# A change to a kernel

A Trainium2 kernel in raw Bass. Each change is traced through the code before it is run; then its result is given, and at the end why.

## The inputs

From the reference program:

~~~python
kernel_name = 'mk_adaln_ffn_d1_seqx_r4_a46738'
_drawn_inputs = setup_inputs
def setup_inputs(seed: int=0):
    np.random.seed(seed)
    _w = jnp.asarray
    def _rec_inputs():
        import jax
        import jax.numpy as jnp
        _rk = jax.random.key(seed)
        x = -7.109e-05 + 0.9999 * jax.random.normal(jax.random.fold_in(_rk, 1), (32, 64, 512), jnp.float32)
        _lenS = 64 - jax.random.randint(jax.random.fold_in(_rk, 7), (32,), 0, max(1, 64 // 4) + 1, jnp.int32)
        _lenS2 = 64 - jax.random.randint(jax.random.fold_in(_rk, 8), (32,), 0, max(1, 64 // 4) + 1, jnp.int32)
        itok_B_1_198 = jax.random.randint(jax.random.fold_in(_rk, 11), (32,), 1, 199, jnp.int32)
        return (x, itok_B_1_198)
    x, itok_B_1_198 = _rec_inputs()
    def _L0_cond_setup():
        import jax, jax.numpy as jnp
        import numpy as np
        B, C, T = (128, 64, 512)
        S, D = (200, 64)
        key = jax.random.key(seed)
        k1, k2, k3 = jax.random.split(key, 3)
        x = jax.random.normal(k1, (B, C, T), dtype=jnp.float32)
        conditions = jax.random.randint(k2, (B,), 0, S, dtype=jnp.int64)
        weights = jax.random.normal(k3, (S, C, D), dtype=jnp.float32) / jnp.sqrt(jnp.float32(C))
        return {'x': x, 'conditions': conditions, 'weights': weights}
    _L0_cond_all = _L0_cond_setup()
    _L0_cond_in = {k: v for k, v in _L0_cond_all.items() if k in ('weights',)}
    del _L0_cond_all
    def _L0_ffn_setup():
        import jax, jax.numpy as jnp
        import numpy as np
        B, S, D = (4, 512, 512)
        E, F, K = (8, 256, 2)
        SF = 256
        EPS = 1e-06
        def _rmsnorm(x, w, eps=EPS):
            var = jnp.mean(x * x, axis=-1, keepdims=True)
            return x * jax.lax.rsqrt(var + eps) * w
        key = jax.random.key(seed)
        ks = jax.random.split(key, 9)
        g = lambda k, shape, scale: jax.random.normal(k, shape, jnp.float32) * scale
        return {'x': g(ks[0], (B, S, D), 1.0), 'rms_weight': jnp.ones((D,), jnp.float32), 'router_w': g(ks[1], (D, E), 0.02), 'w_gate': g(ks[2], (E, D, F), 0.02), 'w_up': g(ks[3], (E, D, F), 0.02), 'w_down': g(ks[4], (E, F, D), 0.02), 'sw_gate': g(ks[5], (D, SF), 0.02), 'sw_up': g(ks[6], (D, SF), 0.02), 'sw_down': g(ks[7], (SF, D), 0.02)}
    _L0_ffn_all = _L0_ffn_setup()
    _L0_ffn_in = {k: v for k, v in _L0_ffn_all.items() if k in ('rms_weight', 'router_w', 'w_gate', 'w_up', 'w_down', 'sw_gate', 'sw_up', 'sw_down')}
    del _L0_ffn_all
    return {'x': x, 'itok_B_1_198': itok_B_1_198, 'L0_cond_weights': _L0_cond_in['weights'], 'L0_ffn_rms_weight': _L0_ffn_in['rms_weight'], 'L0_ffn_router_w': _L0_ffn_in['router_w'], 'L0_ffn_w_gate': _L0_ffn_in['w_gate'], 'L0_ffn_w_up': _L0_ffn_in['w_up'], 'L0_ffn_w_down': _L0_ffn_in['w_down'], 'L0_ffn_sw_gate': _L0_ffn_in['sw_gate'], 'L0_ffn_sw_up': _L0_ffn_in['sw_up'], 'L0_ffn_sw_down': _L0_ffn_in['sw_down']}
def setup_inputs(seed=0):
    import zlib
    import numpy as np
    out = dict(_drawn_inputs(seed))
    spreads = {'L0_ffn_rms_weight': (1.0, 0.6)}
    factors = {}
    for name, (base, spread) in spreads.items():
        noise = np.random.default_rng([zlib.crc32(name.encode()), seed]).standard_normal(out[name].shape)
        drawn = base * np.exp(spread * noise) if base else spread * noise
        out[name] = jnp.asarray(drawn.astype(out[name].dtype))
    for name, factor in factors.items():
        out[name] = (out[name] * factor).astype(out[name].dtype)
    return out
~~~

## The kernel

This version passes the check below. Parts that the changes do not touch are left out, as marked.

~~~python
from contextlib import ExitStack
import concourse.bass as bass
from concourse import mybir
from concourse.bass import IndirectOffsetOnAxis
ALU = mybir.AluOpType
ACT = mybir.ActivationFunctionType
F32 = mybir.dt.float32
F16 = mybir.dt.float16
I32 = mybir.dt.int32
U32 = mybir.dt.uint32
AX = mybir.AxisListType
P = 128
EPS = 1e-6
H_SHIFT = 11
W_SHIFT = 14
A_SHIFT = 14
EXPONENT = 0x7F800000
RSQRT_SEED = 0x5F3759DF
TINY = 1e-30
HUGE = 1e36
PARTS = ((0, 0), (0, 1), (1, 0))
def adaln_moe_kernel(nc, x, cond, cond_w, rms_w, router_w, w_gate, w_up, w_down, s_gate, s_up, s_down, out):
    B, C, D = x.shape
    S = cond_w.shape[0]
    E, F = w_gate.shape[0], w_gate.shape[2]
    TOP = 2
    NE = E + 1
    NT = B * C // P
    PB = P // C
    ST = 3
    NP = NT // 2
    DC, FC = D // P, F // P
    GU, DN = DC * 2 * F, FC * D
    WE = GU + DN
    NR = TOP * NT + E - 1
    SA = NT // 2
    R0, R1 = SA, SA + NR
    N = NT + NR
    UNROLLED = R0 + 2
    COMBINE_LAG = 4
    assert SA == NP and E == NP and (R1 - 1 - UNROLLED) % 2 == 0
    x_rows = x.rearrange("b c t -> (b c) t")
    out_rows = out.rearrange("b c t -> (b c) t")
    cond_rows = cond_w.rearrange("s c d -> (s c) d")
    h_rows = nc.dram_tensor("h_rows", (NT * P, D), F32).ap()
    odd_T = nc.dram_tensor("odd_T", (NP * P, 2 * D), F16).ap()
    y_routed = nc.dram_tensor("y_routed", (NR * P, D), F32).ap()
    base = nc.dram_tensor("base", (NP * P, D), F32).ap()
    with ExitStack() as ctx:
        def sb(name, shape, dt=F32):
            return ctx.enter_context(nc.sbuf_tensor(name, shape, dt))
        def psum(name):
            return ctx.enter_context(nc.psum_tensor(name, [P, D], F32))
        def sem(name):
            return ctx.enter_context(nc.semaphore(name))
        W_all = sb("W", [P, NE * 2 * WE + NP // 2 * D * 2], F16)
        W = W_all[:, 0:NE * 2 * WE].rearrange("p (e l w) -> p e l w", e=NE, l=2)
        Wf = W_all[:, :].bitcast(F32)
        x_odd = Wf[:, (NE - 2) * WE:(NE - 2) * WE + NP * D].rearrange("p (i d) -> p i d", d=D)
        x_even = Wf[:, (NE - 2) * WE + NP * D:(NE - 2) * WE + NT * D].rearrange("p (i d) -> p i d", d=D)
        y_mine = Wf[:, WE:WE + TOP * NT * D].rearrange("p (n k d) -> p n k d", n=NT, k=TOP)
        y_last = Wf[:, WE + TOP * NT * D:WE + (TOP * NT + NP) * D].rearrange("p (j d) -> p j d", d=D)
        stage = sb("stage", [P, ST, WE])
        h = sb("h", [P, 4, D])
        one_hot_row = h[:, :, :].rearrange("p s d -> p (s d)").bitcast(F16).rearrange("p (m s) -> p m s", s=P)
        sums_early = stage[:, 0:2, :].rearrange("p s w -> p (s w)").rearrange("p (j k d) -> p j k d", k=2, d=D)
        sums_late = h[:, :, :].rearrange("p (j k) d -> p j k d", k=2)
        JE = 2 * WE // (2 * D)
        oddT = sb("oddT", [P, 2, D], F16)
        rows = sb("rows", [P, 2, D])
        rowsT = sb("rowsT", [P, 2, 2, D], F16)
        a = sb("a", [P, 2, F])
        a_scaled = sb("a_scaled", [P, 2, F])
        silu = sb("silu", [P, 2, F])
        aT = sb("aT", [P, 2, 2, F], F16)
        y = sb("y", [P, 2, D])
        cw = sb("cw", [P, NT, C])
# ... lines 78 to 114 left out
        top = sb("top", [P, TOP, NT])
        tsum = sb("tsum", [P, NT])
        sel = sb("sel", [P, NT, E], F16)
        before = sb("before", [P, P], F16)
# ... lines 119 to 147 left out
        pG = [psum("pG0"), psum("pG1")]
        pY = [psum("pY0"), psum("pY1")]
        pH = [psum("pH0"), psum("pH1")]
        pT = [psum("pT0"), psum("pT1")]
        pC = [pG[1], pY[1], pT[0], pT[1]]
        pLogits = pH[0][:, 0:2 * E]
        pRank = pY[1][:, 0:NT * E]
        pCount = pY[1][:, NT * E:NT * E + E]
        pRows = pY[1][:, 0:NR]
        small_loaded = sem("small_loaded")
        x_loaded = [sem(f"x_loaded{g}") for g in range(3)]
# ... lines 159 to 182 left out
        wscale_ready = sem("wscale_ready")
        gu_hi_ready = sem("gu_hi_ready")
        dn_hi_ready = sem("dn_hi_ready")
        gu_lo_ready = sem("gu_lo_ready")
        dn_scaled = sem("dn_scaled")
        dn_lo_ready = sem("dn_lo_ready")
        exp_in = sem("exp_in")
        exp_out = sem("exp_out")
        sel_ready = sem("sel_ready")
        rank_ready = sem("rank_ready")
        rank_taken = sem("rank_taken")
        places_ready = sem("places_ready")
        steps_marked = sem("steps_marked")
        step_hots_ready = sem("step_hots_ready")
        row_hots_ready = sem("row_hots_ready")
        inverse_ready = sem("inverse_ready")
        rows_table = sem("rows_table")
        step_tables = sem("step_tables")
        rows_loaded = [sem("rows_loaded0"), sem("rows_loaded1")]
        gathered = [sem("gathered0"), sem("gathered1")]
        rowsT_ready = sem("rowsT_ready")
        rhi_ready = sem("rhi_ready")
        rlo_ready = sem("rlo_ready")
        gu_ready = sem("gu_ready")
        silu_ready = sem("silu_ready")
        a_ready = sem("a_ready")
        row_scales = sem("row_scales")
        as_ready = sem("as_ready")
        aT_ready = sem("aT_ready")
        ahi_ready = sem("ahi_ready")
        alo_ready = sem("alo_ready")
        down_ready = sem("down_ready")
        y_ready = sem("y_ready")
        y_stored = [sem("y_stored0"), sem("y_stored1")]
        sums_loaded = sem("sums_loaded")
        y_gathered = [sem(f"y_gathered{n}") for n in range(NT)]
        c_part = sem("c_part")
        c_done = sem("c_done")
        out_written = sem("out_written")
        block = ctx.enter_context(nc.Block())
        def stored(eng, t):
            eng.wait_ge(y_stored[t % 2], 16 * (t // 2 + 1))
        def tile_of(n):
            return n + 1 - 2 * (n % 2)
        def over_rows(ap, width):
            return ap.rearrange("p (m o) -> p m o", o=1).to_broadcast([P, ap.shape[-1], width])
        def over_choices(ap, width):
            return ap.rearrange("p (o s) -> p o s", o=1).to_broadcast([P, TOP * NT, width])
        def gu_chunk(part, c):
            return part.rearrange("p (m c f) -> p c m f", m=2, c=DC)[:, c]
        @block.sync
        def _(sp):
            sp.dma_start(cond_i[:, :], cond.rearrange("(a b) -> a b", a=1).to_broadcast([P, B])).then_inc(small_loaded, 16)
            sp.dma_start(rms[:, :], rms_w.rearrange("(p c) -> p c", c=DC)).then_inc(small_loaded, 16)
            sp.dma_start(router_raw[:, :, :], router_w.rearrange("(p c) e -> p c e", c=DC)).then_inc(small_loaded, 16)
            x_pairs = x_rows.rearrange("(j k p) t -> p j k t", k=2, p=P)
            out_pairs = out_rows.rearrange("(j k p) t -> p j k t", k=2, p=P)
            base_tiles = base.rearrange("(j p) t -> p j t", p=P)
            def load_x(g, lo, hi):
                sp.dma_start(x_even[:, lo:hi, :], x_pairs[:, lo:hi, 0, :]).then_inc(x_loaded[g], 16)
                sp.dma_start(x_odd[:, lo:hi, :], x_pairs[:, lo:hi, 1, :]).then_inc(x_loaded[g], 16)
            def load_expert(n, gate, up, down):
                s = n % ST
                sp.dma_start(stage[:, s, 0:DC * F], gate.rearrange("(p c) f -> p (c f)", c=DC)).then_inc(stage_loaded[s], 16)
                sp.dma_start(stage[:, s, DC * F:GU], up.rearrange("(p c) f -> p (c f)", c=DC)).then_inc(stage_loaded[s], 16)
                sp.dma_start(stage[:, s, GU:WE], down.rearrange("(p c) d -> p (c d)", c=FC)).then_inc(stage_loaded[s], 16)
# ... lines 249 to 255 left out
            def store_h(b, m, f):
                s = 2 * (m % 2)
                sp.wait_ge(h_ready, 2 * b + 2)
                if f:
                    sp.wait_ge(h_stored, 16 * b)
                sp.dma_start(h_rows[bass.ds(b * 2 * P, 2 * P), :].rearrange("(i p) t -> p i t", p=P),
                             h[:, s:s + 2, :]).then_inc(h_stored, 16)
            def next_weights(b):
                sp.wait_ge(gu_lo_ready, b + 1)
                sp.wait_ge(dn_lo_ready, b + 1)
                e = b + ST - 1
                load_expert(b + ST, w_gate[e], w_up[e], w_down[e])
            def store_y(t, k):
                sp.wait_ge(y_ready, t + 1)
                dst = base[t * P:(t + 1) * P, :] if isinstance(t, int) and t < R0 else y_routed[bass.ds((t - R0) * P, P), :]
                sp.dma_start(dst, y[:, k, :]).then_inc(y_stored[k], 16)
            for b in range(NP):
                store_h(b, b % 2, b)
                if b >= 3:
                    store_y(b - 3, (b - 3) % 2)
                sp.wait_ge(odd_lo_ready, b + 1)
                sp.dma_start(odd_T[b * P:(b + 1) * P, :], oddT[:, :, :].rearrange("p l d -> p (l d)")).then_inc(odd_stored, 16)
                if b + ST < NE:
                    next_weights(b)
            for t in range(NP - 3, NP):
                store_y(t, t % 2)
            def load_rows(t):
                sp.wait_ge(gu_ready, t - 1)
                sp.dma_start(rowsT[:, t % 2, :, :].rearrange("p l d -> p (l d)"),
                             odd_T[(t - R1) * P:(t - R1 + 1) * P, :]).then_inc(rows_loaded[t % 2], 16)
            sp.wait_ge(gu_lo_ready, NE)
            sp.wait_ge(dn_lo_ready, NE)
            sp.wait_ge(inverse_ready, 1)
            stored(sp, NP - 2)
            stored(sp, NP - 1)
            with sp.Fori(0, JE) as j:
                store_y(2 * j + R0, 0)
                sp.dma_start(sums_early[:, bass.ds(j, 1), 0, :], x_pairs[:, bass.ds(j, 1), 1, :]).then_inc(sums_loaded, 16)
                store_y(2 * j + (R0 + 1), 1)
                sp.dma_start(sums_early[:, bass.ds(j, 1), 1, :], base_tiles[:, bass.ds(j, 1), :]).then_inc(sums_loaded, 16)
            for j in range(JE, NP):
                store_y(2 * j + R0, 0)
                sp.dma_start(sums_late[:, j - JE, 0, :], x_pairs[:, j, 1, :]).then_inc(sums_loaded, 16)
                store_y(2 * j + R0 + 1, 1)
                sp.dma_start(sums_late[:, j - JE, 1, :], base_tiles[:, j, :]).then_inc(sums_loaded, 16)
            with sp.Fori(R0 // 2 + NP, (R1 - 5) // 2) as g:
                for k in range(2):
                    store_y(2 * g + k, k)
            sp.wait_ge(odd_stored, 16 * NP)
            for t in range(R1 - 5, N - 3):
                if t < R1:
                    store_y(t, t % 2)
                if t + 3 >= R1:
                    load_rows(t + 3)
            def store_out(n):
                sp.wait_ge(c_done, n + 1)
                j, k = n // 2, n % 2
                src = sums_early[:, j, k, :] if j < JE else sums_late[:, j - JE, k, :]
                sp.dma_start(out_pairs[:, j, 1 - k, :], src).then_inc(out_written, 16)
            for n in range(NT):
                store_out(n)
            sp.wait_ge(out_written, 16 * NT)
        @block.gpsimd
        def _(pool):
            g_ = nc.gpsimd
            small = dict(allow_small_or_imprecise_dtypes=True)
            g_.memset(ident[:, :], 0.0).then_inc(pool_done, 1)
            g_.memset(before[:, :], 1.0).then_inc(pool_done, 1)
            g_.memset(bd[:, :, :], 0.0).then_inc(pool_done, 1)
            for b in range(PB):
                pool.wait_ge(pool_done, 3 + b)
                g_.iota(row_in_c[b * C:(b + 1) * C, :], [[0, 1]], base=0, channel_multiplier=1, **small).then_inc(pool_done, 1)
            pool.wait_ge(small_loaded, 48)
            pool.wait_ge(pool_done, 3 + PB)
            g_.tensor_scalar(cond_f[:, :], cond_i[:, :], 0.0, S - 1.0, ALU.max, ALU.min).then_inc(pool_done, 1)
            pool.wait_ge(pool_done, 4 + PB)
            for b in range(PB):
                if b:
                    pool.wait_ge(idx_ready, b)
                part = slice(b * C, (b + 1) * C)
                mine = cond_f[part, :].rearrange("p (i b) -> p b i", b=PB)[:, b, :]
                g_.tensor_scalar(cond_idx[part, :], mine, float(C), row_in_c[part, 0:1],
                                 ALU.mult, ALU.add).then_inc(idx_ready, 1)
            pool.wait_ge(idx_ready, PB)
            def gather_cond(g):
                for i in range(2 * g, 2 * g + 2):
                    g_.indirect_dma_start(out=cw[:, i, :], out_offset=None, in_=cond_rows,
                                          in_offset=IndirectOffsetOnAxis(ap=cond_idx[:, i:i + 1], axis=0)
                                          ).then_inc(cw_loaded[g], 16)
# ... lines 345 to 350 left out
            def reduce_max(n, k):
                pool.wait_ge(wmax_ready, n + 1)
                pool.wait_ge(dmax_ready, n + 1)
                g_.partition_all_reduce(gmx[:, k, :], mx[:, k, :], P, bass.bass_isa.ReduceOp.max).then_inc(wgmax_ready, 1)
            def down_low(n, k, f):
                e = n
                pool.wait_ge(wscale_ready, n + 1)
                g_.tensor_scalar(down_scaled[:, :], stage[:, n % ST, GU:WE], scl[:, k, 1:2], None, ALU.mult).then_inc(dn_scaled, 1)
                pool.wait_ge(dn_hi_ready, n + 1)
                pool.wait_ge(dn_scaled, n + 1)
                g_.tensor_tensor(W[:, e, 1, GU:WE], down_scaled[:, :], W[:, e, 0, GU:WE], ALU.subtract).then_inc(dn_lo_ready, 1)
            pool.wait_ge(small_reduced, 1)
            g_.partition_all_reduce(small_gmax[:, :], small_max[:, :], P, bass.bass_isa.ReduceOp.max).then_inc(small_ready, 1)
            reduce_max(0, 0)
            g_.affine_select(out=before[:, :], in_=before[:, :], compare_op=ALU.is_gt, fill=0.0,
                             base=0, pattern=[[1, P]], channel_multiplier=-1).then_inc(const_ready, 1)
            g_.memset(ones[:, :], 1.0).then_inc(const_ready, 1)
            g_.iota(iota_row[:, :], [[1, P]], base=0, channel_multiplier=0, **small).then_inc(const_ready, 1)
            g_.iota(iota_step[:, :], [[1, NR]], base=0, channel_multiplier=0, **small).then_inc(const_ready, 1)
            g_.iota(iota_tile[:, :], [[1, NR]], base=0, channel_multiplier=0, **small).then_inc(const_ready, 1)
            g_.iota(iota_e[:, :], [[1, E]], base=0, channel_multiplier=0, **small).then_inc(const_ready, 1)
            g_.iota(token[:, :], [[P, NT]], base=0, channel_multiplier=1, **small).then_inc(const_ready, 1)
# ... lines 373 to 381 left out
            for k in range(TOP):
                mine = one_hot_step[:, k * NT:(k + 1) * NT, :]
                g_.tensor_tensor(mine, mine, over_rows(token[:, :], NR), ALU.mult).then_inc(step_hots_ready, 1)
            pool.wait_ge(rows_table, 1)
            pool.wait_ge(h_stored, 16 * NP)
            for t in range(R0, R1):
                if t >= R0 + 2:
                    pool.wait_ge(rowsT_ready, t - R0 - 1)
                g_.indirect_dma_start(out=rows[:, t % 2, :], out_offset=None, in_=h_rows,
                                      in_offset=IndirectOffsetOnAxis(ap=step_rows[:, t:t + 1], axis=0)
                                      ).then_inc(gathered[t % 2], 16)
            pool.wait_ge(down_ready, R1)
            for t in (R1 - 2, R1 - 1):
                stored(pool, t)
# ... lines 396 to 402 left out
        def _(dve):
            v = nc.vector
            links = [0]
            def link(ins):
                links[0] += 1
                ins.then_inc(dve_step, 1)
                dve.wait_ge(dve_step, links[0])
# ... lines 410 to 416 left out
            def split_router():
                dve.wait_ge(small_ready, 1)
                link(v.tensor_scalar(router_pw2[:, :], small_gmax[:, 1:2], TINY, HUGE, ALU.max, ALU.min))
                link(v.tensor_scalar(router_pw2[:, :].bitcast(U32), router_pw2[:, :].bitcast(U32), EXPONENT, None, ALU.bitwise_and))
                v.tensor_scalar(router_unscale[:, :], router_pw2[:, :], float(2.0 ** -(W_SHIFT + H_SHIFT)), None, ALU.mult)
                link(v.reciprocal(router_scl[:, :], router_pw2[:, :]))
                link(v.tensor_scalar(router_scl[:, :], router_scl[:, :], float(2 ** W_SHIFT), None, ALU.mult))
                link(v.tensor_scalar(router16[:, 0], router[:, :, :], router_scl[:, 0:1], None, ALU.mult))
                v.scalar_tensor_tensor(router16[:, 1], router[:, :, :], router_scl[:, 0:1], router16[:, 0],
                                       ALU.mult, ALU.subtract).then_inc(router_ready, 1)
            def weight_scale(n, k, e):
                dve.wait_ge(wgmax_ready, n + 1)
                v.tensor_scalar(mxc[:, 1:2], gmx[:, k, 1:2], TINY, HUGE, ALU.max, ALU.min)
                link(v.tensor_scalar(mxc[:, 0:1], gmx[:, k, 0:1], small_gmax[:, 0:1], TINY, ALU.mult, ALU.max))
                link(v.tensor_scalar(mxc[:, 0:1], mxc[:, 0:1], HUGE, None, ALU.min))
                link(v.tensor_scalar(pw2[:, :].bitcast(U32), mxc[:, :].bitcast(U32), EXPONENT, None, ALU.bitwise_and))
                v.tensor_scalar(unscale[:, 0, bass.ds(e, 1)], pw2[:, 0:1], float(2.0 ** -(W_SHIFT + H_SHIFT)), None, ALU.mult)
                v.tensor_scalar(unscale[:, 1, bass.ds(e, 1)], pw2[:, 1:2], float(2.0 ** -W_SHIFT), None, ALU.mult)
                link(v.reciprocal(inv2[:, :], pw2[:, :]))
                link(v.tensor_scalar(scl[:, k, :], inv2[:, :], float(2 ** W_SHIFT), None, ALU.mult))
                v.tensor_scalar(row_scl[:, k, :], rms[:, :], scl[:, k, 0:1], None, ALU.mult).then_inc(wscale_ready, 1)
            def down_max(n, k):
                dve.wait_ge(stage_loaded[n % ST], 48 * (n // ST + 1))
                if n >= 2:
                    dve.wait_ge(wgmax_ready, n - 1)
                v.tensor_reduce(mx[:, k, 1:2], stage[:, n % ST, GU:WE], AX.X, ALU.max, apply_absolute_value=True).then_inc(dmax_ready, 1)
            def gate_up_low(n, k, e, b=None):
                dve.wait_ge(wscale_ready, n + 1)
                for c in range(DC):
                    if b is not None:
                        norm_factors(b, (5 + c,))
                    dve.wait_ge(gu_hi_ready, DC * n + c + 1)
                    ins = v.scalar_tensor_tensor(gu_chunk(W[:, e, 1, 0:GU], c), gu_chunk(stage[:, n % ST, 0:GU], c),
                                                 row_scl[:, k, c:c + 1], gu_chunk(W[:, e, 0, 0:GU], c),
                                                 ALU.mult, ALU.subtract)
                ins.then_inc(gu_lo_ready, 1)
# ... lines 453 to 473 left out
            def odd_low(b):
                dve.wait_ge(odd_hi_ready, b + 1)
                v.tensor_tensor(oddT[:, 1, :], pH[1][:, :], oddT[:, 0, :], ALU.subtract).then_inc(odd_lo_ready, 1)
            def diagonal(i, k):
                for b in range(PB):
                    part = slice(b * C, (b + 1) * C)
                    v.tensor_copy(bd[part, k, b * C:(b + 1) * C], cw[part, i, :]).then_inc(bd_ready, 1)
            def diagonals(b, m):
                for j in range(2):
                    dve.wait_ge(cond_done, 2 * b + j + 1)
                    diagonal(2 * b + 4 + j, 2 * m + j)
            def rows_low(t, k, bank):
                dve.wait_ge(rhi_ready, t + 1)
                v.tensor_tensor(rowsT[:, k, 1, :], pH[bank][:, :], rowsT[:, k, 0, :], ALU.subtract).then_inc(rlo_ready, 1)
            def gated(t, k, f, bank):
                dve.wait_ge(silu_ready, t + 1)
                if f >= 2:
                    dve.wait_ge(as_ready, t - 1)
                one = bass.ds(t, 1)
                v.scalar_tensor_tensor(a[:, k, :], pG[bank][:, F:2 * F], step_unscale[:, 0, one], silu[:, k, :],
                                       ALU.mult, ALU.mult).then_inc(a_ready, 1)
                dve.wait_ge(a_ready, t + 1)
                v.tensor_reduce(amax[:, k:k + 1], a[:, k, :], AX.X, ALU.max, apply_absolute_value=True).then_inc(row_scales, 1)
                dve.wait_ge(row_scales, 4 * t + 1)
                v.tensor_scalar(q[:, one], amax[:, k:k + 1], TINY, float(2.0 ** -A_SHIFT), ALU.max, ALU.mult).then_inc(row_scales, 1)
                dve.wait_ge(row_scales, 4 * t + 2)
                v.reciprocal(r[:, one], q[:, one]).then_inc(row_scales, 1)
                v.tensor_tensor(y_scale[:, one], q[:, one], step_unscale[:, 1, one], ALU.mult).then_inc(row_scales, 1)
            def a_low(t, k, source):
                dve.wait_ge(ahi_ready, t + 1)
                v.tensor_tensor(aT[:, k, 1, :], source[:, 0:F], aT[:, k, 0, :], ALU.subtract).then_inc(alo_ready, 1)
            def take_base(t, k, f):
                dve.wait_ge(down_ready, t + 1)
                dve.wait_ge(row_scales, 4 * t + 4)
                if f >= 2:
                    dve.wait_ge(y_stored[k], 16 * (t // 2) if isinstance(t, int) else 8 * (t - k))
                v.scalar_tensor_tensor(y[:, k, :], pY[0][:, :], y_scale[:, bass.ds(t, 1)], x_even[:, t, :],
                                       ALU.mult, ALU.add).then_inc(y_ready, 1)
            def take_logits(b):
                dve.wait_ge(routed, b + 1)
                v.tensor_scalar(logits[:, bass.ds(2 * b, 2), :], pLogits.rearrange("p (i e) -> p i e", e=E),
                                router_unscale[:, 0:1], None, ALU.mult).then_inc(logits_taken, 1)
            def pair(b, m):
# ... lines 517 to 535 left out
                weight_scale(b + 1, 1 - m, b + 1)
            def step(t, k):
                inside = isinstance(t, int)
                if not inside or t + 1 < R1:
                    rows_low(t + 1, 1 - k, 1 - k)
                if not inside or t < N:
                    gated(t, k, 2, k)
                if not inside or (t > R0 and t <= N):
                    a_low(t - 1, 1 - k, pT[1 - k])
            def wide(ap):
                return ap.rearrange("p (i o) -> p i o", o=1).to_broadcast([P, NT, E])
            def exp_input():
                dve.wait_ge(logits_taken, NP)
                link(v.tensor_reduce(red[:, :], logits[:, :, :], AX.X, ALU.max))
                v.tensor_tensor(logits[:, :, :], logits[:, :, :], wide(red[:, :]), ALU.subtract).then_inc(exp_in, 1)
                for e in range(E):
                    ins = v.memset(prefer[:, :, e], float(E - e))
                dve.wait_ge(const_ready, 9)
                link(ins)
            def choose():
# ... lines 556 to 559 left out
                for k in range(TOP):
# ... lines 561 to 565 left out
                    if k == 0:
                        link(v.scalar_tensor_tensor(probs[:, :, :], chosen[:, k], -2.0, probs[:, :, :], ALU.mult, ALU.add))
                v.tensor_tensor(sel[:, :, :], chosen[:, 0], chosen[:, 1], ALU.add).then_inc(sel_ready, 1)
                link(v.tensor_tensor(tsum[:, :], top[:, 0, :], top[:, 1, :], ALU.add))
                link(v.reciprocal(tsum[:, :], tsum[:, :]))
                for k in range(TOP):
                    link(v.tensor_tensor(top[:, k, :], top[:, k, :], tsum[:, :], ALU.mult))
            def place():
                dve.wait_ge(rank_ready, 1)
                link(v.tensor_scalar(tiles_i[:, 0, :], pCount, float(P - 1), None, ALU.add))
                link(v.tensor_scalar(tiles_i[:, 1, :], tiles_i[:, 0, :], P.bit_length() - 1, None, ALU.logical_shift_right))
                link(v.tensor_copy(tiles_f[:, :], tiles_i[:, 1, :]))
                link(v.tensor_tensor(tiles_below[:, :, :], is_below[:, :, :],
                                     tiles_f[:, :].rearrange("p (o e) -> p o e", o=1).to_broadcast([P, E, E]), ALU.mult))
                link(v.tensor_reduce(start[:, :], tiles_below[:, :, :], AX.X, ALU.add))
                link(v.tensor_scalar(start_row[:, :], start[:, :], float(P), None, ALU.mult))
                by_tile = start_row[:, :].rearrange("p (o e) -> p o e", o=1).to_broadcast([P, NT, E])
                v.tensor_tensor(slot_e[:, :, :], pRank.rearrange("p (i e) -> p i e", e=E), by_tile, ALU.add).then_inc(rank_taken, 1)
                dve.wait_ge(rank_taken, 1)
                each = slot_e[:, :, :].rearrange("p (o i) e -> p o (i e)", o=1).to_broadcast([P, TOP, NT * E])
                flat_picks = picks[:, :, :, :].rearrange("p k i e -> p k (i e)")
                link(v.tensor_tensor(flat_picks, chosen[:, :, :, :].rearrange("p k i e -> p k (i e)"), each, ALU.mult))
                link(v.tensor_reduce(slot_f[:, :, :].rearrange("p k i -> p (k i)"),
                                     picks[:, :, :, :].rearrange("p k i e -> p (k i) e"), AX.X, ALU.add))
                link(v.tensor_copy(slot_i[:, :, :], slot_f[:, :, :]))
                flat = slot_i[:, :, :].rearrange("p k i -> p (k i)")
# ... lines 592 to 595 left out
                dve.wait_ge(h_stored, 16 * NP)
                v.tensor_tensor(one_hot_step[:, :, :], over_choices(iota_step[:, :], NR), over_rows(split_f[:, 1, :], NR),
                                ALU.is_equal).then_inc(steps_marked, 1)
                v.tensor_tensor(one_hot_row[:, :, :], over_choices(iota_row[:, :], P), over_rows(split_f[:, 0, :], P),
                                ALU.is_equal).then_inc(row_hots_ready, 1)
            def routed_rows():
                dve.wait_ge(inverse_ready, 1)
                v.tensor_copy(step_rows[:, R0:R1], pRows).then_inc(rows_table, 1)
            def tables():
                steps_over = iota_tile[:, :].rearrange("p (t o) -> p t o", o=1)
                started = is_e[:, :, 0:E - 1]
                link(v.tensor_tensor(started, steps_over.to_broadcast([P, NR, E - 1]),
                                     start[:, 1:E].rearrange("p (o e) -> p o e", o=1).to_broadcast([P, NR, E - 1]), ALU.is_ge))
                link(v.tensor_reduce(expert_f[:, :], started, AX.X, ALU.add))
                v.tensor_scalar(expert[:, R0:R1], expert_f[:, :], 1.0, None, ALU.add)
                link(v.tensor_tensor(is_e[:, :, :], expert_f[:, :].rearrange("p (t o) -> p t o", o=1).to_broadcast([P, NR, E]),
                                     iota_e[:, :].rearrange("p (o e) -> p o e", o=1).to_broadcast([P, NR, E]), ALU.is_equal))
                dve.wait_ge(dn_lo_ready, NE)
                for m in range(2):
                    ins = v.tensor_tensor(by_e[:, m], is_e[:, :, :],
                                          unscale[:, m, 1:NE].rearrange("p (o e) -> p o e", o=1).to_broadcast([P, NR, E]), ALU.mult)
                link(ins)
                v.tensor_reduce(step_unscale[:, :, R0:R1], by_e[:, :, :, :], AX.X, ALU.add).then_inc(step_tables, 1)
            def shared_unscale():
                for m in range(2):
                    for lo, hi in ((0, R0), (R1, N)):
                        ins = v.tensor_scalar(step_unscale[:, m, lo:hi], amax[:, 0:1].to_broadcast([P, hi - lo]), 0.0,
                                              unscale[:, m, 0:1], ALU.mult, ALU.add)
                link(ins)
                v.memset(amax[:, :], 0.0).then_inc(step_tables, 1)
            def combine(n):
                i, j, k = tile_of(n), n // 2, n % 2
                o = sums_early[:, j, k, :] if j < JE else sums_late[:, j - JE, k, :]
                dve.wait_ge(sums_loaded, 16 * NT)
                if n >= 1:
                    dve.wait_ge(c_done, n)
                if k == 0:
                    dve.wait_ge(y_ready, R1 + j + 1)
                    v.tensor_tensor(o, o, y_last[:, j, :], ALU.add).then_inc(c_part, 1)
                    dve.wait_ge(c_part, 3 * j + 1)
                dve.wait_ge(y_gathered[n], 32)
                v.scalar_tensor_tensor(o, y_mine[:, n, 0, :], top[:, 0, i:i + 1], o, ALU.mult, ALU.add).then_inc(c_part, 1)
                dve.wait_ge(c_part, 3 * j + 2 + k)
                v.scalar_tensor_tensor(o, y_mine[:, n, 1, :], top[:, 1, i:i + 1], o, ALU.mult, ALU.add).then_inc(c_done, 1)
            dve.wait_ge(pool_done, 3 + PB)
            link(v.memset(amax[:, :], 0.0))
            for i in range(4):
                if i % 2 == 0:
                    dve.wait_ge(cw_loaded[i // 2], 32)
                diagonal(i, i)
            norm_factors(0)
            down_max(0, 0)
            split_router()
            weight_scale(0, 0, 0)
            dve.wait_ge(const_ready, 9)
            link(v.tensor_tensor(is_below[:, :, :], iota_e[:, :].rearrange("p (e o) -> p e o", o=1).to_broadcast([P, E, E]),
                                 iota_e[:, :].rearrange("p (o e) -> p o e", o=1).to_broadcast([P, E, E]), ALU.is_gt))
            shared_unscale()
            for b in range(NP):
                pair(b, b % 2)
            exp_input()
            take_base(R0 - 3, 1, 2)
            choose()
            a_low(R0 - 2, 0, pY[0])
            place()
            gated(R0 - 1, 1, 2, 0)
            take_base(R0 - 2, 0, 2)
            routed_rows()
            a_low(R0 - 1, 1, pY[0])
            gate_up_low(NE - 1, 0, NE - 1)
            tables()
            take_base(R0 - 1, 1, 2)
            rows_low(R0, 0, 0)
            step(R0, 0)
            step(R0 + 1, 1)
            with dve.Fori(0, (R1 - 1 - UNROLLED) // 2) as g:
                for j in range(2):
                    step(2 * g + (UNROLLED + j), j)
            n = 0
            for t in range(R1 - 1, N + 1):
                step(t, t % 2)
                if t >= R1 + COMBINE_LAG:
                    for _ in range(2):
                        combine(n)
                        n += 1
            while n < NT:
                combine(n)
                n += 1
        @block.scalar
        def _(act):
            sc = nc.scalar
            def square(i, k):
                act.wait_ge(cond_done, i + 1)
                if not isinstance(i, int) or i > 0:
                    act.wait_ge(ss_ready, i)
                sc.activation(junk[:, :], pC[k][:, :], ACT.Square, accum_out=ss[:, bass.ds(i, 1)]).then_inc(ss_ready, 1)
            def normalise(b, j, m, f):
                i, k = 2 * b + j, 2 * m + j
                act.wait_ge(norm_step, 12 * (b + 1))
                if f >= 2:
                    act.wait_ge(hT_ready, i - 3)
                    act.wait_ge(h_stored, 16 * (b - 1))
                sc.activation(h[:, k, :], pC[k][:, :], ACT.Copy, scale=rstd[:, bass.ds(i, 1)]).then_inc(h_ready, 1)
            def weight_sums(n, k):
                act.wait_ge(stage_loaded[n % ST], 48 * (n // ST + 1))
                sc.activation(W[:, n, 0, 0:GU], stage[:, n % ST, 0:GU], ACT.Abs, accum_out=mx[:, k, 0:1]).then_inc(wmax_ready, 1)
            def high(n, k):
                act.wait_ge(wscale_ready, n + 1)
                for c in range(DC):
                    sc.activation(gu_chunk(W[:, n, 0, 0:GU], c), gu_chunk(stage[:, n % ST, 0:GU], c), ACT.Copy,
                                  scale=row_scl[:, k, c:c + 1]).then_inc(gu_hi_ready, 1)
                sc.activation(W[:, n, 0, GU:WE], stage[:, n % ST, GU:WE], ACT.Copy, scale=scl[:, k, 1:2]).then_inc(dn_hi_ready, 1)
            def rows_high(t, k, f, bank):
                if f >= 2:
                    act.wait_ge(gu_ready, t - 1)
                sc.activation(rowsT[:, k, 0, :], pH[bank][:, :], ACT.Copy).then_inc(rhi_ready, 1)
            def odd_high(b):
                act.wait_ge(hT_ready, 2 * b + 2)
                if b >= 1:
                    act.wait_ge(routed, b)
                    act.wait_ge(odd_stored, 16 * b)
                sc.activation(oddT[:, 0, :], pH[1][:, :], ACT.Copy).then_inc(odd_hi_ready, 1)
            def silu_gate(t, k, f, bank):
                act.wait_ge(gu_ready, t + 1)
                if f >= 2:
                    act.wait_ge(a_ready, t - 1)
                sc.activation(silu[:, k, :], pG[bank][:, 0:F], ACT.Silu, scale=step_unscale[:, 0, bass.ds(t, 1)]).then_inc(silu_ready, 1)
            def scale_rows(t, k, f):
                act.wait_ge(row_scales, 4 * t + 3)
                if f >= 2:
                    act.wait_ge(aT_ready, t - 1)
                sc.activation(a_scaled[:, k, :], a[:, k, :], ACT.Copy, scale=r[:, bass.ds(t, 1)]).then_inc(as_ready, 1)
            def a_high(t, k, f, source):
                act.wait_ge(aT_ready, t + 1)
                if f >= 2:
                    act.wait_ge(down_ready, t - 1)
                sc.activation(aT[:, k, 0, :], source[:, 0:F], ACT.Copy).then_inc(ahi_ready, 1)
            def take_y(t, k):
                act.wait_ge(down_ready, t + 1)
                act.wait_ge(row_scales, 4 * t + 4)
                last = isinstance(t, int) and t >= R1
                if not last:
                    act.wait_ge(y_stored[k], 16 * (t // 2) if isinstance(t, int) else 8 * (t - k))
                dst = y_last[:, t - R1, :] if last else y[:, k, :]
                sc.activation(dst, pY[k][:, :], ACT.Copy, scale=y_scale[:, bass.ds(t, 1)]).then_inc(y_ready, 1)
# ... lines 741 to 771 left out
            a_high(R0 - 1, 1, 2, pY[0])
            def step(t, k):
                inside = isinstance(t, int)
                if not inside or t + 1 < R1:
                    act.wait_ge(rowsT_ready, t + 2 - R0)
                    rows_high(t + 1, 1 - k, 2, 1 - k)
                if not inside or t < N:
                    silu_gate(t, k, 2, k)
                if not inside or t >= R0 + 2:
                    take_y(t - 2, k)
                if not inside or t < N:
                    scale_rows(t, k, 2)
                if not inside or (t > R0 and t <= N):
                    a_high(t - 1, 1 - k, 2, pT[1 - k])
            act.wait_ge(rowsT_ready, 1)
            rows_high(R0, 0, 2, 0)
            act.wait_ge(step_tables, 2)
            step(R0, 0)
            step(R0 + 1, 1)
            with act.Fori(0, (R1 - 1 - UNROLLED) // 2) as g:
                for j in range(2):
                    step(2 * g + (UNROLLED + j), j)
            for t in range(R1 - 1, N + 2):
                step(t, t % 2)
        @block.tensor
        def _(pe):
            t_ = nc.tensor
            pe.wait_ge(const_ready, 1)
            def condition(i, k, xt, f):
                pe.wait_ge(bd_ready, PB * (i + 1))
                if f:
                    pe.wait_ge(h_ready, i - 3)
                t_.matmul(pC[k][:, :], bd[:, k, :], xt, start=True, stop=True).then_inc(cond_done, 1)
            def transpose_h(b, j, m, f):
                pe.wait_ge(h_ready, 2 * b + j + 1)
                if f and j == 0:
                    pe.wait_ge(logits_taken, b)
                if f and j == 1:
                    pe.wait_ge(odd_lo_ready, b)
                chunks = h[:, 2 * m + j, :].rearrange("p (d c) -> p c d", c=DC)
                for c in range(DC):
                    ins = t_.transpose(pH[j][:, c * P:(c + 1) * P], chunks[:, c, :], ident[:, :])
                ins.then_inc(hT_ready, 1)
            def route(b, m):
                pe.wait_ge(rlo_ready, b + 1)
                pe.wait_ge(odd_lo_ready, b + 1)
                for j, rowT in enumerate((rowsT[:, m], oddT)):
                    for c in range(DC):
                        for n, (u, w) in enumerate(PARTS):
                            ins = t_.matmul(pLogits[:, j * E:(j + 1) * E], rowT[:, u, c * P:(c + 1) * P], router16[:, w, c, :],
                                            start=(c == 0 and n == 0), stop=(c == DC - 1 and n == 2))
                ins.then_inc(routed, 1)
            def transpose_rows(t, k):
                pe.wait_ge(gathered[k], 8 * (t - k - R0) + 16)
                pe.wait_ge(rlo_ready, t - 1)
                chunks = rows[:, k, :].rearrange("p (d c) -> p c d", c=DC)
                for c in range(DC):
                    ins = t_.transpose(pH[k][:, c * P:(c + 1) * P], chunks[:, c, :], ident[:, :])
                ins.then_inc(rowsT_ready, 1)
            def step_expert(t):
                if isinstance(t, int) and (t < R0 or t >= R1):
                    return 0
                if isinstance(t, int) and t == R0:
                    pe.wait_ge(step_tables, 2)
                return pe.value_load(expert[0:1, bass.ds(t, 1)], min_val=0, max_val=E)
            def gate_up(t, k, e, bank, taken):
                if isinstance(t, int) and t >= R1:
                    pe.wait_ge(rows_loaded[k], 16 * ((t - R1) // 2 + 1))
                else:
                    pe.wait_ge(rlo_ready, t + 1)
                if taken is not None:
                    pe.wait_ge(a_ready, taken)
                for c in range(DC):
                    for m, (u, w) in enumerate(PARTS):
                        ins = t_.matmul(pG[bank][:, :].rearrange("p (m f) -> p m f", m=2), rowsT[:, k, u, c * P:(c + 1) * P],
                                        gu_chunk(W[:, e, w, 0:GU], c),
                                        start=(c == 0 and m == 0), stop=(c == DC - 1 and m == 2))
                ins.then_inc(gu_ready, 1)
            def transpose_a(t, k, bank, free):
                pe.wait_ge(as_ready, t + 1)
                if free is not None:
                    pe.wait_ge(*free)
                chunks = a_scaled[:, k, :].rearrange("p (f c) -> p c f", c=FC)
                for c in range(FC):
                    ins = t_.transpose(bank[:, c * P:(c + 1) * P], chunks[:, c, :], ident[:, :])
                ins.then_inc(aT_ready, 1)
            def down(t, k, e, bank, taken):
                pe.wait_ge(alo_ready, t + 1)
                if taken is not None:
                    pe.wait_ge(y_ready, taken)
                for c in range(FC):
                    for m, (u, w) in enumerate(PARTS):
                        ins = t_.matmul(bank[:, :], aT[:, k, u, c * P:(c + 1) * P], W[:, e, w, GU + c * D:GU + (c + 1) * D],
                                        start=(c == 0 and m == 0), stop=(c == FC - 1 and m == 2))
                ins.then_inc(down_ready, 1)
            def pair(b, m):
                for j in range(2):
                    transpose_h(b, j, m, b)
                if b + 2 < NP:
                    if b % 2 == 0 and b < 4:
                        pe.wait_ge(x_loaded[b // 2 + 1], 32)
                    condition(2 * b + 4, 2 * m, x_even[:, b + 2, :], 1)
# ... lines 874 to 876 left out
                if b >= 1:
                    gate_up(b - 1, 1 - m, 0, 0, b - 1 if b >= 2 else None)
                if b >= 2:
                    transpose_a(b - 2, m, pY[0], (y_ready, b - 2) if b >= 3 else None)
                if b == 0:
                    pe.wait_ge(router_ready, 1)
# ... lines 883 to 893 left out
            def ranks():
                pe.wait_ge(sel_ready, 1)
                pe.wait_ge(const_ready, 9)
                flat = sel[:, :, :].rearrange("p i e -> p (i e)")
                t_.matmul(pRank, before[:, :], flat, start=True, stop=False)
                for n in range(1, NT):
                    t_.matmul(pRank[:, n * E:], ones[:, :], flat[:, 0:(NT - n) * E], start=False, stop=(n == NT - 1))
                for n in range(NT):
                    ins = t_.matmul(pCount, ones[:, :], sel[:, n, :], start=(n == 0), stop=(n == NT - 1))
                ins.then_inc(rank_ready, 1)
            def invert():
                pe.wait_ge(row_hots_ready, 1)
                pe.wait_ge(step_hots_ready, TOP)
                pe.wait_ge(rank_taken, 1)
                for m in range(TOP * NT):
                    ins = t_.matmul(pRows, one_hot_row[:, m, :], one_hot_step[:, m, :], start=(m == 0), stop=(m == TOP * NT - 1))
                ins.then_inc(inverse_ready, 1)
# ... lines 911 to 916 left out
            down(R0 - 1, 1, 0, pY[0], None)
            def step(t, k):
                inside = isinstance(t, int)
                if not inside or t + 1 < R1:
                    transpose_rows(t + 1, 1 - k)
                if not inside or t < N:
                    gate_up(t, k, step_expert(t), k, t if inside and t == R0 else t - 1)
                if not inside or t >= R0 + 2:
                    if inside and t == R0 + 3:
                        pe.wait_ge(rows_table, 1)
                    down(t - 2, k, step_expert(t - 2), pY[k], t - 2 if inside and t == R0 + 2 else t - 3)
                if not inside or (t > R0 and t <= N):
                    transpose_a(t - 1, 1 - k, pT[1 - k], (alo_ready, t - 2))
# ... lines 930 to 940 left out
_INS = ['x', 'itok_B_1_198', 'L0_cond_weights', 'L0_ffn_rms_weight', 'L0_ffn_router_w', 'L0_ffn_w_gate', 'L0_ffn_w_up',
        'L0_ffn_w_down', 'L0_ffn_sw_gate', 'L0_ffn_sw_up', 'L0_ffn_sw_down']
def kernel(**inputs):
# ... lines 944 to 949 left out
    for name in _INS:
        a = _np.ascontiguousarray(inputs[name])
        arrays[f"in_{name}_dram"] = a
        args.append(nc.dram_tensor(f"in_{name}_dram", a.shape, _mybir.dt.from_np(a.dtype), kind="ExternalInput").ap())
    shape = inputs['x'].shape
    args.append(nc.dram_tensor("out_dram", tuple(shape), _mybir.dt.float32, kind="ExternalOutput").ap())
# ... lines 956 to 959 left out
~~~

## The check

Each version is built for the chip and then run in the instruction-level simulator with its race detector on. The run must end, and the outputs must be finite and agree with the reference within bounds. A version can fail by a data race, a semaphore race, a deadlock, NaN or inf, wrong values, a read of memory that it has not written, or a refusal by the build. The simulator fills memory that was never written with NaN and refuses most reads of bytes that still belong to an earlier tile.

## Change 1, to the kernel above

~~~diff
--- before.py
+++ after.py
@@ -198,7 +198,7 @@
         inverse_ready = sem("inverse_ready")
         rows_table = sem("rows_table")
         step_tables = sem("step_tables")
-        rows_loaded = [sem("rows_loaded0"), sem("rows_loaded1")]
+        rows_loaded = [sem(f"rows_loaded{s}") for s in range(4)]
         gathered = [sem("gathered0"), sem("gathered1")]
         rowsT_ready = sem("rowsT_ready")
         rhi_ready = sem("rhi_ready")
@@ -216,14 +216,20 @@
         y_stored = [sem("y_stored0"), sem("y_stored1")]
         sums_loaded = sem("sums_loaded")
         y_gathered = [sem(f"y_gathered{n}") for n in range(NT)]
-        c_part = sem("c_part")
-        c_done = sem("c_done")
+        summed = sem("summed")
         out_written = sem("out_written")
         block = ctx.enter_context(nc.Block())
         def stored(eng, t):
             eng.wait_ge(y_stored[t % 2], 16 * (t // 2 + 1))
         def tile_of(n):
             return n + 1 - 2 * (n % 2)
+        def last_T(t):
+            j = t - R1
+            if j % 4 < 2:
+                return rows[:, j % 4, :].bitcast(F16).rearrange("p (l d) -> p l d", l=2)
+            return rowsT[:, j % 2, :, :]
+        def sum_of(j, k):
+            return sums_early[:, j, k, :] if j < JE else sums_late[:, j - JE, k, :]
         def over_rows(ap, width):
             return ap.rearrange("p (m o) -> p m o", o=1).to_broadcast([P, ap.shape[-1], width])
         def over_choices(ap, width):
@@ -280,9 +286,12 @@
             for t in range(NP - 3, NP):
                 store_y(t, t % 2)
             def load_rows(t):
-                sp.wait_ge(gu_ready, t - 1)
-                sp.dma_start(rowsT[:, t % 2, :, :].rearrange("p l d -> p (l d)"),
-                             odd_T[(t - R1) * P:(t - R1 + 1) * P, :]).then_inc(rows_loaded[t % 2], 16)
+                j = t - R1
+                if j < 2:
+                    sp.wait_ge(rowsT_ready, NR)
+                else:
+                    sp.wait_ge(gu_ready, R1 + max(0, j - 3))
+                sp.dma_start(last_T(t), odd_T[j * P:(j + 1) * P, :].rearrange("p (l d) -> p l d", l=2)).then_inc(rows_loaded[j % 4], 16)
             sp.wait_ge(gu_lo_ready, NE)
             sp.wait_ge(dn_lo_ready, NE)
             sp.wait_ge(inverse_ready, 1)
@@ -302,18 +311,21 @@
                 for k in range(2):
                     store_y(2 * g + k, k)
             sp.wait_ge(odd_stored, 16 * NP)
-            for t in range(R1 - 5, N - 3):
-                if t < R1:
-                    store_y(t, t % 2)
-                if t + 3 >= R1:
-                    load_rows(t + 3)
-            def store_out(n):
-                sp.wait_ge(c_done, n + 1)
-                j, k = n // 2, n % 2
-                src = sums_early[:, j, k, :] if j < JE else sums_late[:, j - JE, k, :]
-                sp.dma_start(out_pairs[:, j, 1 - k, :], src).then_inc(out_written, 16)
-            for n in range(NT):
-                store_out(n)
+            store_y(R1 - 5, (R1 - 5) % 2)
+            load_rows(R1)
+            load_rows(R1 + 1)
+            store_y(R1 - 4, (R1 - 4) % 2)
+            store_y(R1 - 3, (R1 - 3) % 2)
+            load_rows(R1 + 2)
+            load_rows(R1 + 3)
+            store_y(R1 - 2, (R1 - 2) % 2)
+            store_y(R1 - 1, (R1 - 1) % 2)
+            for t in range(R1 + 4, N):
+                load_rows(t)
+            for j in range(NP):
+                for k in (1, 0):
+                    sp.wait_ge(summed, 5 * j + 5 - k)
+                    sp.dma_start(out_pairs[:, j, 1 - k, :], sum_of(j, k)).then_inc(out_written, 16)
             sp.wait_ge(out_written, 16 * NT)
         @block.gpsimd
         def _(pool):
@@ -623,20 +635,21 @@
                                               unscale[:, m, 0:1], ALU.mult, ALU.add)
                 link(ins)
                 v.memset(amax[:, :], 0.0).then_inc(step_tables, 1)
-            def combine(n):
-                i, j, k = tile_of(n), n // 2, n % 2
-                o = sums_early[:, j, k, :] if j < JE else sums_late[:, j - JE, k, :]
-                dve.wait_ge(sums_loaded, 16 * NT)
-                if n >= 1:
-                    dve.wait_ge(c_done, n)
-                if k == 0:
+            def combine(j, part):
+                k, what = ((0, -1), (1, 0), (0, 0), (1, 1), (0, 1))[part]
+                o = sum_of(j, k)
+                if j == 0 and part == 0:
+                    dve.wait_ge(sums_loaded, 16 * NT)
+                if part >= 2:
+                    dve.wait_ge(summed, 5 * j + part - 1)
+                if what < 0:
                     dve.wait_ge(y_ready, R1 + j + 1)
-                    v.tensor_tensor(o, o, y_last[:, j, :], ALU.add).then_inc(c_part, 1)
-                    dve.wait_ge(c_part, 3 * j + 1)
+                    v.tensor_tensor(o, o, y_last[:, j, :], ALU.add).then_inc(summed, 1)
+                    return
+                n = 2 * j + k
                 dve.wait_ge(y_gathered[n], 32)
-                v.scalar_tensor_tensor(o, y_mine[:, n, 0, :], top[:, 0, i:i + 1], o, ALU.mult, ALU.add).then_inc(c_part, 1)
-                dve.wait_ge(c_part, 3 * j + 2 + k)
-                v.scalar_tensor_tensor(o, y_mine[:, n, 1, :], top[:, 1, i:i + 1], o, ALU.mult, ALU.add).then_inc(c_done, 1)
+                i = tile_of(n)
+                v.scalar_tensor_tensor(o, y_mine[:, n, what, :], top[:, what, i:i + 1], o, ALU.mult, ALU.add).then_inc(summed, 1)
             dve.wait_ge(pool_done, 3 + PB)
             link(v.memset(amax[:, :], 0.0))
             for i in range(4):
@@ -671,16 +684,19 @@
             with dve.Fori(0, (R1 - 1 - UNROLLED) // 2) as g:
                 for j in range(2):
                     step(2 * g + (UNROLLED + j), j)
-            n = 0
             for t in range(R1 - 1, N + 1):
-                step(t, t % 2)
-                if t >= R1 + COMBINE_LAG:
-                    for _ in range(2):
-                        combine(n)
-                        n += 1
-            while n < NT:
-                combine(n)
-                n += 1
+                j = t - R1 - COMBINE_LAG
+                if t < N:
+                    gated(t, t % 2, 2, t % 2)
+                if j >= 0:
+                    combine(j, 0)
+                a_low(t - 1, (t - 1) % 2, pT[(t - 1) % 2])
+                if j >= 0:
+                    for part in range(1, 5):
+                        combine(j, part)
+            for j in range(N + 1 - R1 - COMBINE_LAG, NP):
+                for part in range(5):
+                    combine(j, part)
         @block.scalar
         def _(act):
             sc = nc.scalar
@@ -836,14 +852,15 @@
                 return pe.value_load(expert[0:1, bass.ds(t, 1)], min_val=0, max_val=E)
             def gate_up(t, k, e, bank, taken):
                 if isinstance(t, int) and t >= R1:
-                    pe.wait_ge(rows_loaded[k], 16 * ((t - R1) // 2 + 1))
+                    pe.wait_ge(rows_loaded[(t - R1) % 4], 16 * ((t - R1) // 4 + 1))
                 else:
                     pe.wait_ge(rlo_ready, t + 1)
                 if taken is not None:
                     pe.wait_ge(a_ready, taken)
+                rowT = last_T(t) if isinstance(t, int) and t >= R1 else rowsT[:, k]
                 for c in range(DC):
                     for m, (u, w) in enumerate(PARTS):
-                        ins = t_.matmul(pG[bank][:, :].rearrange("p (m f) -> p m f", m=2), rowsT[:, k, u, c * P:(c + 1) * P],
+                        ins = t_.matmul(pG[bank][:, :].rearrange("p (m f) -> p m f", m=2), rowT[:, u, c * P:(c + 1) * P],
                                         gu_chunk(W[:, e, w, 0:GU], c),
                                         start=(c == 0 and m == 0), stop=(c == DC - 1 and m == 2))
                 ins.then_inc(gu_ready, 1)
~~~

### Trace

1. The hunks, in the diff's order.
   - `rows_loaded` grows from two semaphores to four.
   - `c_part` and `c_done` go; `summed` replaces them. The net change is one more semaphore.
   - New helpers are `last_T(t)` (bytes of `rows` seen as F16, or of `rowsT`) and `sum_of(j, k)`.
   - `load_rows` gets new waits, a new target and a new semaphore index.
   - The tail of the sync queue is written out: stores 42 to 46, loads 47 to 54, then the output stores on `summed`.
   - `combine(n)` becomes `combine(j, part)` with five parts per pair.
   - The vector tail replaces `step` by `gated`, `combine(j, 0)`, `a_low` and parts 1 to 4.
   - `gate_up` waits on the new semaphores and reads `rowT`.

2. Constants: NT = 16, NP = 8, NR = 39, R0 = 8, R1 = 47, N = 55, JE = 6, WE = 3072, D = 512, COMBINE_LAG = 4.

3. Shapes of `last_T`. `rows[:, j % 4, :]` is 512 fp32 per partition, 2048 bytes, so 1024 F16 that split into `l=2, d=512`. This matches `rowsT[:, k]`, [P, 2, 512]. The `odd_T` row block is [128, 1024] F16 and is split the same way. Both DMA sides are F16, so the sync queue makes no cast. The matmul's stationary slice `rowT[:, u, c * P:(c + 1) * P]` is 128 contiguous F16 at an even byte address. For `rows[:, 1, :]` the bitcast acts on a slice that starts at element 512, which is byte 2048 and aligned for either dtype. The operand is legal.

4. Who else holds `rows` when loads j = 0 and 1 write it? Gathers for t = 8..46 write it, and `transpose_rows` reads it. Each transposition waits `gathered[k]`, and `rowsT_ready` counts 39 of them in all. `sp.wait_ge(rowsT_ready, NR)` therefore means that the last gathers (45 in slot 1, 46 in slot 0) have landed and been read. Matmuls complete in program order by the Trainium skill's TensorE page, so 39 covers them all. Neither a write-after-read nor a write-after-write remains open.

5. Who holds `rowsT` when j = 2 and 3 write it? The wait is `gu_ready` >= 47 + max(0, j - 3) = 47, so `gate_up(0..46)` are done. Slot 0 was last read by t = 46 and slot 1 by t = 45. Their ScalarE and VectorE writers are ordered before through `rlo_ready`. Closed.

6. Reuse for j = 4..7.
   - j = 4 goes into `rows[0]`, read by `gate_up(47)`; it waits 48.
   - j = 5 goes into `rows[1]`, read by 48; it waits 49.
   - j = 6 goes into `rowsT[0]`, read by 49; it waits 50.
   - j = 7 goes into `rowsT[1]`, read by 50; it waits 51.

   Each wait is exactly the reader's count. On `rows_loaded[j % 4]`, `gate_up` waits 16 for j < 4 and 32 after. Load j + 4 is issued only after the reader of load j has finished, so two DMAs are never in flight on one of these semaphores. The DMA page's warning on shared semaphores is met.

7. Is `odd_T` complete before load 47? `sp.wait_ge(odd_stored, 16 * NP)` still stands before `store_y(R1 - 5, ...)`.

8. Can the sync queue now deadlock? The Fori covers g = 12..20, t = 24..41, so store 42 is next and slot 42 % 2 = 0 agrees.
   - Store 42 needs `take_y(42)` in ScalarE step 44, whose `y_stored[0]` wait is 16 * 21; even tiles 0..40 are 21 stores. Met.
   - Load 47 needs `transpose_rows(46)` at the start of PE step 45. That needs gather 46 (`rowsT_ready` >= 37) and `rlo_ready` >= 45 (vector step 43). No store of 43 is involved.
   - Store 43 needs `take_y(43)` on 21 odd stores, 1..41. Store 44 needs `take_y(44)` on 22 even ones, which store 42 completes.
   - Loads 49 and 50 need `gate_up(46)`, which ScalarE step 46 awaited already in `silu_gate(46)`, ahead of `take_y(44)`.
   - Store 45 comes from ScalarE step 47, behind `silu_gate(47)`. That needs load 47, already issued. Store 46 comes from step 48 and needs load 48, also issued.
   - Loads 51..54 need `gate_up(47..50)`, whose loads 47..50 were issued earlier.

   There is no cycle.

9. Vector tail, t = 46..55. The old `step(46)` made `rows_low(47)` only if 47 < 47, so nothing is lost there. `gated` runs for t <= 54 and `a_low(t - 1)` covers 45..54, as before. `combine` runs at t = 51..55 for j = 0..4, and the final range(5, 8) gives 5, 6, 7.

10. Does `combine(j, 0)` ahead of `a_low(t - 1)` block? At t = 51 it waits `y_ready` >= 48, i.e. `take_y(47)` in ScalarE step 49. That rests on `down(47)` in PE step 49 and on `a_low(47)`, issued at t = 48. At t = 55 it waits 52: `take_y(51)`, `down(51)`, and `a_low(51)` issued at t = 52. Every source lies before the blocked `a_low`. The one `sums_loaded` wait of 256 matches 16 DMAs issued before the loop of stores 24..41. The `y_gathered` waits rest on pool's wait for stores 45 and 46, which step 8 shows to come. The gather lines themselves are left out; the diff does not change them.

11. Does `summed` order the in-place sums? For one j, the parts give increments 5j+1 .. 5j+5. Part 2 (k=0, choice 0) waits 5j+1, which covers part 0. Part 3 (k=1, choice 1) waits 5j+2, which covers part 1. Part 4 (k=0, choice 1) waits 5j+3, which covers part 2. All increments come from VectorE, whose queue the Trainium skill's PSUM page calls strict FIFO. The passing `gated` also increments `row_scales` twice without a wait between, and `scale_rows` counts on the third being `r`. Part 1 after part 0 needs no wait, since k differs, and so do the bytes. `y_last` is read only by part 0, under `y_ready`.

12. Output stores: k = 1 waits 5j+4, where part 3 is its last write; k = 0 waits 5j+5, part 4. `tile_of(2j)` is 2j+1 and `tile_of(2j+1)` is 2j, which agrees with `1 - k`. There are 16 stores, so `out_written` reaches 256. The only order of sums that moves is between different halves; each half keeps base, choice 0, choice 1.

13. Removed names: no printed line after the change still uses `c_done` or `c_part`. The left-out lines in pool and PE cannot be checked for them.

14. Forecast: no fault was found. The riskiest new access is the load of `odd_T` into the bytes of `rows`, closed by `sp.wait_ge(rowsT_ready, NR)` and, on reuse, by `sp.wait_ge(gu_ready, R1 + max(0, j - 3))`. A pass is expected.

Verdict before the run: it passes the check (chance of passing: 89 in 100).

### Result

The version passed the check.

## Why change 1 passed

A near version failed with a semaphore race:

~~~text
SemaphoreRace: SP (I-273) increments semaphore 155:rows_loaded0 from 16 to 32 and is not ordered after PE (I-3588)'s wait for it >= 16, which can be met by SP (I-265) (incremented it to 16) and also by this update: on hardware the wait may pass after either.
~~~

From that version to this one:

~~~diff
--- before.py
+++ after.py
@@ -38,5 +38,5 @@
     N = NT + NR
     UNROLLED = R0 + 2
-    COMBINE_LAG = 3
+    COMBINE_LAG = 4
     assert SA == NP and E == NP and (R1 - 1 - UNROLLED) % 2 == 0
     x_rows = x.rearrange("b c t -> (b c) t")
@@ -199,5 +199,5 @@
         rows_table = sem("rows_table")
         step_tables = sem("step_tables")
-        rows_loaded = [sem("rows_loaded0"), sem("rows_loaded1")]
+        rows_loaded = [sem(f"rows_loaded{s}") for s in range(4)]
         gathered = [sem("gathered0"), sem("gathered1")]
         rowsT_ready = sem("rowsT_ready")
@@ -292,5 +292,5 @@
                 else:
                     sp.wait_ge(gu_ready, R1 + max(0, j - 3))
-                sp.dma_start(last_T(t), odd_T[j * P:(j + 1) * P, :].rearrange("p (l d) -> p l d", l=2)).then_inc(rows_loaded[j % 2], 16)
+                sp.dma_start(last_T(t), odd_T[j * P:(j + 1) * P, :].rearrange("p (l d) -> p l d", l=2)).then_inc(rows_loaded[j % 4], 16)
             sp.wait_ge(gu_lo_ready, NE)
             sp.wait_ge(dn_lo_ready, NE)
@@ -853,5 +853,5 @@
             def gate_up(t, k, e, bank, taken):
                 if isinstance(t, int) and t >= R1:
-                    pe.wait_ge(rows_loaded[(t - R1) % 2], 16 * ((t - R1) // 2 + 1))
+                    pe.wait_ge(rows_loaded[(t - R1) % 4], 16 * ((t - R1) // 4 + 1))
                 else:
                     pe.wait_ge(rlo_ready, t + 1)
~~~

The risk is in reusing the load semaphores. Loads 0 to 3 run ahead: j = 2 and 3 wait only `gu_ready` >= 47, which means `gate_up(46)` is done. That does not show that `gate_up(47)` has passed its wait for load 0.

The near version incremented `rows_loaded[j % 2]`. Load 2 could therefore take `rows_loaded0` from 16 to 32 while PE's wait for >= 16 was still open. The message names that pair: SP (I-273) is likely load 2, SP (I-265) load 0, and PE (I-3588) the wait in `gate_up(47)`.

Here `rows_loaded[j % 4]` gives the four early loads a semaphore each. Reuse starts at j = 4, behind `sp.wait_ge(gu_ready, R1 + max(0, j - 3))` = 48, the count that `gate_up(47)` raises after its own wait. Loads 5, 6 and 7 wait 49, 50 and 51 in the same way.

The rule behind the message: an increment that could also meet a wait must be ordered after that wait or after the increments that the wait counts. The DMA page says why a chip cares: engines finish separately, so counts from two DMAs in flight can add up to 16 before the first has landed.

The kernel before the change was safe with two semaphores because `sp.wait_ge(gu_ready, t - 1)` held each load until `gate_up(t - 2)`, the earlier waiter, was done.

The trace in hindsight. The forecast was right, and step 6 decided it: it paired each reuse wait, 48 to 51, with the reader's count and noted that no two DMAs share a semaphore in flight. The near version's failure is what that step excludes.

Step 12 is false where it says "each half keeps base, choice 0, choice 1". Only the k = 1 half starts from `base_tiles`. The k = 0 half is loaded from `x_pairs[..., 1, :]` and then adds `y_last`, choice 0 and choice 1. The order within each half is unchanged, so the conclusion stands.

Steps 10 and 13 left the unprinted pool and PE lines open. The pass settles for the simulator that the gathers arrive and that no removed name is still used.

To carry over. When loads are made to run further ahead, check that each reuse of a completion semaphore is ordered after the consumer's wait on the previous count or after the increments which that wait counts, as well as checking that the buffer is free. Four loads ahead here, none ordered after another's increment and each awaited separately, needed four semaphores.
